# A change to a kernel

A Trainium2 kernel in raw Bass. Each change is traced through the code before it is run; then its result is given, and at the end why.

## The inputs

From the reference program:

~~~python
kernel_name = 'mk_seq_preln_d2_jaxref_r4_c2e89f'
~~~

The reference program's inputs, by name, type and shape:

~~~text
L0_attn_x: float32 [4, 1024, 256]
L0_attn_w_qkv: float32 [768, 256]
L0_attn_w_swiglu: float32 [512, 256]
L0_attn_w_out: float32 [256, 256]
L0_ffn_wqkv: float32 [2, 256, 1536]
L0_ffn_q_scale: float32 [2, 64]
L0_ffn_k_scale: float32 [2, 64]
L0_ffn_wo: float32 [2, 512, 256]
L0_ffn_ln_g: float32 [2, 256]
L0_ffn_ln_b: float32 [2, 256]
L0_ffn_w1: float32 [2, 256, 1364]
L0_ffn_b1: float32 [2, 1364]
L0_ffn_w2: float32 [2, 682, 256]
L0_ffn_b2: float32 [2, 256]
L1_attn_w_qkvw: float32 [256, 1024]
L1_attn_w_out: float32 [256, 256]
L1_ffn_w_gate: float32 [704, 256]
L1_ffn_w_up: float32 [704, 256]
L1_ffn_w_down: float32 [256, 704]
~~~

## The kernel

This version passes the check below. Parts that the changes do not touch are left out, as marked.

~~~python
from contextlib import ExitStack
import numpy as np
import concourse.bass as bass
from concourse import mybir
F32 = mybir.dt.float32
BF16 = mybir.dt.bfloat16
I32 = mybir.dt.int32
ALU = mybir.AluOpType
ACT = mybir.ActivationFunctionType
AX_X = mybir.AxisListType.X
P = 128
B = 4
T = 8
D = 256
KD = D // P
HEADS, DH = 8, 64
INNER = HEADS * DH
HID = 682
HC = 6
LAYERS = 2
LN_EPS = 1e-5
RMS_EPS = 1.1920929e-07
G4, C4, D4 = 4, 16, 4
I4, R4 = 16, 64
GROUPS = 2 * G4
RING_D = (("q", 0), ("q", 2), ("v", 3), ("q", 4), ("q", 6))
RING_P = (("v", 0), ("q", 1), ("v", 1), ("v", 2), ("q", 3), ("v", 4), ("v", 5), ("q", 5), ("v", 6), ("v", 7), ("q", 7))
QK_D, QK_P = [u for x, u in RING_D if x == "q"], [u for x, u in RING_P if x == "q"]
PV_D, PV_P = [u for x, u in RING_D if x == "v"], [u for x, u in RING_P if x == "v"]
FF = 704
QB = 16
MASKED = -1e30
MAGIC = 1.5 * 2.0 ** 22
EXPONENT = 0x7F800000
TIES_DOWN = 1.0 - 2.0 ** -24
# ... lines 36 to 38 left out
ARENA = 28160
def ordinal(t, s, lag=0, per=1, done=0):
    if isinstance(t, int) and B * t + s - lag < 0:
        return None
    return t * (B * per) + ((s - lag) * per + done)
def wait(eng, sem, value):
    if value is not None:
        eng.wait_ge(sem, value)
def hold(eng, sem, value, held):
    wait(eng, sem, value)
    eng.sem_inc(held, 1)
def back(t, s, n):
    return t + (s - n) // B, (s - n) % B
# ... lines 52 to 64 left out
def valid(t, s):
    return not isinstance(t, int) or 0 <= t < T
def at_least(n, least):
    return not isinstance(n, int) or n >= least
def build(nc, io):
    with ExitStack() as ctx:
        def sb(name, shape, dt=F32):
            return ctx.enter_context(nc.sbuf_tensor(name, shape, dt))
        def sem(name):
            return ctx.enter_context(nc.semaphore(name))
        bank = [ctx.enter_context(nc.psum_tensor(f"bank{i}", [P, 512], F32)) for i in range(8)]
        X = sb("X", [P, T, B, D])
        F = sb("F", [P, 2, T, B, D])
# ... lines 78 to 85 left out
            def take(*shape):
                nonlocal at
                n = int(np.prod(shape))
                v = arena[:, at:at + n]
                at += n
                assert at <= ARENA, at
                if len(shape) == 1:
                    return v
                names = "abcdef"[:len(shape)]
                return v.rearrange(f"p ({' '.join(names)}) -> p {' '.join(names)}",
                                   **{k: m for k, m in zip(names, shape)})
# ... lines 97 to 111 left out
        hs = take(B, D)
# ... lines 113 to 116 left out
        s2_hT = take(2, P)
# ... lines 118 to 141 left out
        XG = X[:].rearrange("p (q b h) g d -> p q b h g d", q=2, b=2)
        QK = F[:].rearrange("p two t s d -> p (two t s d)").rearrange("p (i g z e) -> p i g z e", i=I4, g=G4, z=4)
# ... lines 144 to 162 left out
        s2_in = [sem(f"s2_in{s}") for s in range(B)]
        (s2_hps, s2_hT_ok, s2_q, s2_k, s2_v, s2_sq, s2_vr, s2_rot, s2_ss, s2_mx, s2_rn, s2_add, s2_qk) = (
            sem(f"s2_{x}") for x in ("hps", "hT", "q", "k", "v", "sq", "vr", "rot", "ss", "mx", "rn", "add", "qk"))
# ... lines 166 to 168 left out
        (s3_in, s3_st, s3_mv, s3_ve, s3_rs, s3_hn_ok, s3_hps, s3_hT_ok, s3_ag, s3_gg, s3_hh, s3_y, s3_b2, s3_f) = (
            sem(f"s3_{x}") for x in ("in", "st", "mv", "ve", "rs", "hn", "hps", "hT", "ag", "gg", "hh", "y", "b2", "f"))
# ... lines 171 to 185 left out
        def product4(n, u):
            if u in QK_D:
                return prodD, RING_D.index(("q", u)) % 2, (s4_qD, 4 * n + (QK_D.index(u) + 1))
            return prodP, RING_P.index(("q", u)) % 2, (s4_qP, 4 * n + (QK_P.index(u) + 1))
        def value4(n, u):
            if u in PV_D:
                return prodD, RING_D.index(("v", u)) % 2, (s4_vD, len(PV_D) * n + (PV_D.index(u) + 1))
            return prodP, RING_P.index(("v", u)) % 2, (s4_vP, len(PV_P) * n + (PV_P.index(u) + 1))
        def used4(ring, n, A, V, k):
            def before(at, A, V):
                return [x for x in ring[:at] if (A if x[0] == "q" else V) and (ring.index(x) - k) % 2 == 0]
            mine, step = before(k, A, V), n
            if not mine:
                if isinstance(n, int) and n == 0:
                    return None
                mine, step = before(len(ring), True, not isinstance(n, int) or n > 1), n - 1
            kind, u = mine[-1]
            return (s4_s, 8 * step + (u + 1)) if kind == "q" else (s4_o, 8 * step + (u + 1 - 8))
        def products_qk(eng, ring, prod, ready, n, A, V, u):
            use = used4(ring, n, A, V, ring.index(("q", u)))
            if use is not None:
                hold(eng, *use, held)
            at, I, pos = ring.index(("q", u)) % 2, slice(2 * u, 2 * u + 2), n % G4
            eng.tensor_tensor(prod[:, at], QK[:, I, pos, 0].unsqueeze(2).broadcast_to([P, 2, I4, 64]),
                              QK[:, :, pos, 1].unsqueeze(1).broadcast_to([P, 2, I4, 64]), ALU.mult).then_inc(ready, 1)
        def products_pv(eng, ring, prod, ready, n, A, V, u):
            use = used4(ring, n, A, V, ring.index(("v", u)))
            if use is not None:
                eng.wait_ge(*use)
            hold(eng, s4_e, 8 * (n - 1) + (u + 1), held)
            at, pos = ring.index(("v", u)) % 2, (n - 1) % G4
            for i in range(2):
                ins = eng.tensor_tensor(prod[:, at, i].rearrange("p j (c d) -> p j c d", d=D4),
                                        sc4[:, 2 * u + i].unsqueeze(3).broadcast_to([P, I4, C4, D4]),
                                        QK[:, :, pos, 2].rearrange("p j (c d) -> p j c d", d=D4), ALU.mult)
            ins.then_inc(ready, 1)
        block = ctx.enter_context(nc.Block())
        @block.sync
        def _(sp):
# ... lines 225 to 234 left out
            def attention_weights(l):
                for dst, src in ((wqkv, io["wqkv"][l]), (wo, io["wo"][l]), (qks, io["qks"][l]), (rotA, io["rotA"]),
                                 (rotB, io["rotB"])):
                    sp.dma_start(dst, src).then_inc(lw_in, 16)
            def mlp_weights(l):
                for dst, src in ((w1, "w1"), (w2, "w2"), (lng, "ln"), (b1s, "b1"), (b2s, "b2")):
                    sp.dma_start(dst, io[src][l]).then_inc(mw_in, 16)
            def stage(l, t, s):
                if not (isinstance(t, int) and t == 0):
                    sp.wait_ge(s2_hps, ordinal(t, s, B, done=1) + l * (B * T))
                sp.dma_start(hs[:, s, 0:P], F0[:, t, s, 0:P]).then_inc(s2_in[s], 16)
                sp.dma_start(hs[1:P, s, P:D], F0[0:P - 1, t, s, P:D]).then_inc(s2_in[s], 16)
                prev = io["zero"] if isinstance(t, int) and t == 0 else F0[P - 1:P, t - 1, s, P:D]
                sp.dma_start(hs[0:1, s, P:D], prev).then_inc(s2_in[s], 16)
            def stage3(l, t):
                if not (isinstance(t, int) and t == 0):
                    sp.wait_ge(s3_hn_ok, t + l * T)
                sp.dma_start(hs[:, :, 0:P], F1[:, t, :, 0:P]).then_inc(s3_in, 16)
                sp.dma_start(hs[1:P, :, P:D], F1[0:P - 1, t, :, P:D]).then_inc(s3_in, 16)
                if isinstance(t, int) and t == 0:
                    for s in range(B):
                        sp.dma_start(hs[0:1, s, P:D], io["zero"]).then_inc(s3_in, 16)
                else:
                    for s in range(B):
                        sp.dma_start(hs[0:1, s, P:D], F1[P - 1:P, t - 1, s, P:D]).then_inc(s3_in, 16)
            attention_weights(0)
            mlp_weights(0)
            for l in range(LAYERS):
                if l == 0:
                    sp.wait_ge(s1_f, B)
                else:
                    sp.wait_ge(s3_hn_ok, l * T)
                    sp.wait_ge(s3_f, (l - 1) * T + 2)
                for s in range(B):
                    stage(l, 0, s)
                if l > 0:
                    sp.wait_ge(s3_f, l * T + 1)
                    mlp_weights(l)
                if l == 0:
                    sp.wait_ge(s1_f, B * T)
                with sp.Fori(1, T) as t:
                    for s in range(B):
                        stage(l, t, s)
                sp.wait_ge(s2_hps, (l + 1) * (B * T))
                sp.wait_ge(s2_f, l * (B * T) + B)
                stage3(l, 0)
# ... lines 281 to 304 left out
        def _(pe):
            pe.wait_ge(c_in, 32)
            pe.wait_ge(w1_in, 48)
            pe.wait_ge(c_pool, 1)
            def turn(dst, src):
                pe.transpose(dst[:, 0:P], src[:, 0:P], ident[:])
                return pe.transpose(dst[:, P:D], src[:, P:D], ident[:])
            def s1(t, s):
# ... lines 313 to 315 left out
                if valid(a, b):
                    wait(pe, s1_y_ok, ordinal(a, b, done=1))
                    turn(bank[6], s1_y).then_inc(s1_yps, 1)
                if valid(e, f):
                    wait(pe, s1_kv, ordinal(e, f, done=1))
# ... lines 321 to 326 left out
                if valid(a, b):
                    wait(pe, s1_yT_ok, ordinal(a, b, done=1))
                    wait(pe, s1_sg_ok, ordinal(c, d, done=1) if valid(c, d) else None)
                    for k in range(KD):
                        mm = pe.matmul(bank[5][:], s1_yT[:, k], s1_wug[:, k], start=k == 0, stop=k == KD - 1)
                    mm.then_inc(s1_ug, 1)
                if valid(c, d):
                    wait(pe, s1_sg_ok, ordinal(c, d, done=1))
                    turn(bank[7], s1_sg).then_inc(s1_sps, 1)
                a, b = back(t, s, 2)
                if valid(a, b):
                    wait(pe, s1_hn_ok, ordinal(a, b, done=1))
                    turn(bank[6], s1_hn[:, b % 2]).then_inc(s1_hps, 1)
                if valid(c, d):
                    wait(pe, s1_sT_ok, ordinal(c, d, done=1))
# ... lines 342 to 352 left out
            def s2(l, t, s):
                L = l * (B * T)
                m = back(t, s, 4)
                o = back(t, s, 5)
                n = back(t, s, 2)
                d = back(t, s, 3)
                def scores(p):
                    sl = bank[4 + p % 2][:].rearrange("p (h k) -> p h k", h=2)
                    a, b = m
                    if p >= 2:
                        pe.wait_ge(s2_p, ordinal(a, b, per=4, done=p - 1) + L * 4)
                    v = 0 if isinstance(a, int) and a == 0 else 2 - a % 2
                    pe.matmul(sl, identb[:], maskb[:, v].unsqueeze(1).broadcast_to([P, 2, 2 * P]),
                              start=True, stop=False, skip_group_check=True)
                    for h in range(2):
                        mm = pe.matmul(sl[:, h], qT[:, p, h], kT[:, b, p],
                                       start=False, stop=h == 1, skip_group_check=True)
                    mm.then_inc(s2_s, 1)
                def turn_p(p):
                    a, b = m
                    pe.wait_ge(s2_p, ordinal(a, b, per=4, done=p + 1) + L * 4)
                    w = ordinal(a, b, per=4, done=p)
                    if not (isinstance(a, int) and a == 0 and b == 0 and p == 0):
                        pe.wait_ge(s2_pT, w + L * 4)
                    for j in range(4):
                        mm = pe.transpose(bank[6][:, j * P:(j + 1) * P],
                                          pr[:, p % 2, j // 2, (j % 2) * P:(j % 2 + 1) * P], ident[:])
                    mm.then_inc(s2_pps, 1)
                def values(p):
                    a, b = m
                    pe.wait_ge(s2_pT, ordinal(a, b, per=4, done=p + 1) + L * 4)
                    for h in range(2):
                        c = (2 * p + h) * DH
                        for k in range(2):
                            mm = pe.matmul(bank[7][:, c:c + DH], pT[:, p % 2, 2 * h + k], vr[:, b, k, c:c + DH],
                                           start=k == 0, stop=k == 1)
                    if p == 3:
                        mm.then_inc(s2_o, 1)
                def project(dst, lo, event):
                    for k in range(KD):
                        mm = pe.matmul(dst[:], s2_hT[:, k], wqkv[:, k, lo:lo + 512], start=k == 0, stop=k == KD - 1)
                    mm.then_inc(event, 1)
                def turn_qk(lo, event):
                    for j in range(4):
                        mm = pe.transpose(bank[3][:, j * P:(j + 1) * P], qkA[:, d[1] % 2, lo + j * P:lo + (j + 1) * P], ident[:])
                    mm.then_inc(event, 1)
                if valid(*m):
                    pe.wait_ge(s2_kT, ordinal(*m, done=1) + L)
                    scores(0)
                if valid(*o):
                    pe.wait_ge(s2_on, ordinal(*o, done=1) + L)
                    for j in range(4):
                        mm = pe.transpose(bank[3][:, j * P:(j + 1) * P], on[:, j * P:(j + 1) * P], ident[:])
                    mm.then_inc(s2_ops, 1)
                if valid(*m):
                    scores(1)
                if valid(*n):
                    pe.wait_ge(s2_in[n[1]], (n[0] + l * T) * 48 + 48)
                    if valid(*o):
                        pe.wait_ge(s2_oT, ordinal(*o, done=1) + L)
                    turn(bank[3], hs[:, n[1]]).then_inc(s2_hps, 1)
                if valid(*o):
                    pe.wait_ge(s2_oT, ordinal(*o, done=1) + L)
                    for k in range(4):
                        mm = pe.matmul(bank[7][:, 0:D], oT[:, k], wo[:, k], start=k == 0, stop=k == 3)
                    mm.then_inc(s2_y, 1)
                if valid(*n):
                    pe.wait_ge(s2_hT_ok, ordinal(*n, done=1) + L)
                    if not (isinstance(n[0], int) and n == (0, 0)):
                        pe.wait_ge(s2_rot, ordinal(*n) + L)
                    project(bank[0], 0, s2_q)
                if valid(*m):
                    turn_p(0)
                    scores(2)
                if valid(*n):
                    project(bank[1], INNER, s2_k)
                if valid(*m):
                    if valid(*o):
                        pe.wait_ge(s2_f, ordinal(*o, done=1) + L)
                    values(0)
                    turn_p(1)
                    scores(3)
                if valid(*d):
                    pe.wait_ge(s2_qk, ordinal(*d, done=1) + L)
                    turn_qk(0, s2_qps)
                if valid(*n):
                    if not (isinstance(n[0], int) and n == (0, 0)):
                        pe.wait_ge(s2_vr, ordinal(*n) + L)
                    project(bank[2], 2 * INNER, s2_v)
                if valid(*m):
                    values(1)
                    turn_p(2)
                if valid(*d):
                    pe.wait_ge(s2_qT, ordinal(*d, done=1) + L)
                    turn_qk(INNER, s2_kps)
                if valid(*m):
                    values(2)
                    turn_p(3)
                    values(3)
            def turn3(l, t):
                pe.wait_ge(s3_hn_ok, t + (l * T + 1))
                for k in range(KD):
                    for s in range(B):
                        mm = pe.transpose(bank[k][:, s * P:(s + 1) * P], s3_hn[:, s, k * P:(k + 1) * P], ident[:])
                mm.then_inc(s3_hps, 1)
            def s3(l, t, last):
                def hidden(j):
                    n = min(P, HID - j * P)
                    for half in range(2):
                        for k in range(KD):
                            c = half * HID + j * P
                            mm = pe.matmul(bank[2 + 2 * (j % 2) + half][0:n, :], w1[:, k, c:c + n], s3_hT[:, k],
                                           start=k == 0, stop=k == KD - 1)
                    mm.then_inc(s3_ag, 1)
                def down(j):
                    n = min(P, HID - j * P)
                    pe.wait_ge(s3_hh, (t + l * T) * HC + (j + 1))
                    for s in range(B):
                        o = bank[6 + s // 2][:, (s % 2) * D:(s % 2 + 1) * D]
                        mm = pe.matmul(o, hh[0:n, j, s * P:(s + 1) * P], w2[0:n, j], start=j == 0 and s % 2 == 0,
                                       stop=j == HC - 1, skip_group_check=True)
                    if j == HC - 1:
                        mm.then_inc(s3_y, 1)
# ... lines 476 to 478 left out
                for j in range(HC):
                    if j == 0 and not (isinstance(t, int) and t == 0):
                        pe.wait_ge(s3_f, t + (l * T + 1))
                    down(j) if j < HC - 2 else None
                    if j + 2 < HC:
                        hidden(j + 2)
# ... lines 485 to 499 left out
            def turn4(t):
                pe.wait_ge(s4_h, t + 1)
                if t >= 2:
                    pe.wait_ge(s4_hT, t - 1)
                for s in range(B):
                    mm = turn(bank[2 * (t % 2) + s // 2][:, (s % 2) * D:(s % 2 + 1) * D], h4[:, s])
                mm.then_inc(s4_hps, 1)
            def project4(m, v):
                if at_least(8 * m + v, 2):
                    pe.wait_ge(s4_wq, 8 * m + (v - 1))
                pos = m % G4
                q = 0 if isinstance(m, int) and m < G4 else 1
                cols = slice(256 * pos, 256 * pos + 256) if isinstance(m, int) else bass.ds(pos * 256, 256)
                for h in range(2):
                    for k in range(KD):
                        mm = pe.matmul(bank[6 + v % 2][:, h * 256:(h + 1) * 256],
                                       hT4[:, q, k, 2 * v + h].rearrange("p a b -> p (a b)"), w4[:, k, cols],
                                       start=k == 0, stop=k == KD - 1)
                mm.then_inc(s4_w, 1)
            def sums4(n, u):
                src, at, ready = product4(n, u)
                pe.wait_ge(*ready)
                if at_least(8 * n + u, 2):
                    pe.wait_ge(s4_sub, 8 * n + (u - 1))
                by_d = src[:, at].rearrange("p i j (c d) -> p d (i j c)", d=D4)
                for d in range(D4):
                    mm = pe.matmul(bank[u % 2][:], ident[:], by_d[:, d], start=d == 0, stop=d == D4 - 1)
                mm.then_inc(s4_s, 1)
            def turn_o(n):
                hold(pe, s4_ow, n + 1, held)
                if at_least(n, 1):
                    hold(pe, s4_x, 2 * n, held)
                for a in range(8):
                    mm = pe.transpose(bank[4 + a // 4][:, (a % 4) * P:(a % 4 + 1) * P],
                                      ow4[:, a].rearrange("p h e -> p (h e)"), ident[:])
                mm.then_inc(s4_ops, 1)
            def out4(n, half):
                pe.wait_ge(s4_oT, n + 1)
                lanes = slice(64 * half, 64 * half + 64)
                for bb in range(2):
                    for r in range(4):
                        mm = pe.matmul(bank[4 + half][:, bb * D:(bb + 1) * D],
                                       oT4[lanes, r, bb].rearrange("p i r -> p (i r)"), wo4[lanes, r],
                                       start=r == 0, stop=r == 3)
                mm.then_inc(s4_y, 1)
# ... lines 545 to 596 left out
            def s5(t, s):
# ... lines 598 to 621 left out
                if valid(e, f):
                    wait(pe, s5_xq, ordinal(e, f, done=1))
                    if valid(a, b):
                        wait(pe, s5_hbT, ordinal(a, b, done=1))
                    turn(bank[6], xq5[:, f % 2]).then_inc(s5_xps, 1)
                if valid(a, b):
                    wait(pe, s5_haT, ordinal(a, b, done=1))
# ... lines 629 to 633 left out
        def _(act):
            def s1(t, s):
                c, d = back(t, s, 5)
                if valid(c, d):
                    wait(act, s1_yps, ordinal(c, d, done=1))
                    act.copy(s1_yT, bank[6][:, 0:D].rearrange("p (k n) -> p k n", k=2)).then_inc(s1_yT_ok, 1)
                a, b = back(t, s, 3)
                if valid(a, b):
# ... lines 642 to 651 left out
                if valid(a, b):
                    wait(act, s1_sps, ordinal(a, b, done=1))
                    act.copy(s1_sT, bank[7][:, 0:D].rearrange("p (k n) -> p k n", k=2)).then_inc(s1_sT_ok, 1)
                a, b = back(t, s, 2)
                if valid(a, b):
                    wait(act, s1_hps, ordinal(a, b, done=1))
                    act.copy(s1_hT, bank[6][:, 0:D].rearrange("p (k n) -> p k n", k=2)).then_inc(s1_hT_ok, 1)
                    wait(act, s1_qkv, ordinal(a, b, done=1))
                    for j in range(2):
                        i = act.activation(s1_sq[:, j], bank[2 * (b % 2)][:, j * D:(j + 1) * D], ACT.Square,
                                           scale=1.0 / 16.0, accum_out=ss[:, b % 2, j:j + 1])
                    i.then_inc(s1_ss, 1)
            tiles(act, 8, s1)
            def s2(l, t, s):
                L = l * (B * T)
                m, o, n, d = back(t, s, 4), back(t, s, 5), back(t, s, 2), back(t, s, 3)
                def softmax(p):
                    a, b = m
                    act.wait_ge(s2_max, ordinal(a, b, per=4, done=p + 1) + L * 4)
                    if not (isinstance(a, int) and a == 0 and b == 0 and p < 2):
                        act.wait_ge(s2_pps, ordinal(a, b, per=4, done=p - 1) + L * 4)
                    if p == 0 and not (isinstance(a, int) and a == 0 and b < 2):
                        act.wait_ge(s2_rsm, ordinal(a, b, 2, done=1) + L)
                    for h in range(2):
                        i = act.activation(pr[:, p % 2, h], bank[4 + p % 2][:, h * 2 * P:(h + 1) * 2 * P], ACT.Exp,
                                           bias=nmx[:, p % 2, h:h + 1], accum_out=sm[:, b % 2, 2 * p + h:2 * p + h + 1])
                    i.then_inc(s2_p, 1)
                if valid(*o):
                    act.wait_ge(s2_ops, ordinal(*o, done=1) + L)
                    act.copy(oT, bank[3][:].rearrange("p (k n) -> p k n", k=4)).then_inc(s2_oT, 1)
                if valid(*n):
                    act.wait_ge(s2_hps, ordinal(*n, done=1) + L)
                    act.copy(s2_hT, bank[3][:, 0:D].rearrange("p (k n) -> p k n", k=2)).then_inc(s2_hT_ok, 1)
                if valid(*m):
                    softmax(0)
                    softmax(1)
                    softmax(2)
                if valid(*n):
                    act.wait_ge(s2_k, ordinal(*n, done=1) + L)
                    if not (isinstance(n[0], int) and n == (0, 0)):
                        act.wait_ge(s2_add, ordinal(*n) + L)
                    act.activation(sq[:, 0:INNER], bank[0][:], ACT.Square)
                    act.activation(sq[:, INNER:2 * INNER], bank[1][:], ACT.Square).then_inc(s2_sq, 1)
                if valid(*d):
                    act.wait_ge(s2_qps, ordinal(*d, done=1) + L)
                    for h in range(2):
                        i = act.copy(qT[h * DH:(h + 1) * DH, :, h],
                                     bank[3][h * DH:(h + 1) * DH, :].rearrange("p (k n) -> p k n", k=4))
                    i.then_inc(s2_qT, 1)
                if valid(*m):
                    softmax(3)
                if valid(*n):
                    a, b = n
                    act.wait_ge(s2_v, ordinal(a, b, done=1) + L)
                    act.copy(vr[:, b, a % 2, :], bank[2][:]).then_inc(s2_vr, 1)
                if valid(*d):
                    a, b = d
                    act.wait_ge(s2_kps, ordinal(a, b, done=1) + L)
                    act.copy(kT[:, b, :, bass.ds((a % 2) * P, P)] if not isinstance(a, int)
                             else kT[:, b, :, (a % 2) * P:(a % 2 + 1) * P],
                             bank[3][:].rearrange("p (k n) -> p k n", k=4)).then_inc(s2_kT, 1)
            def turn3(l, t):
                act.wait_ge(s3_hps, t + (l * T + 1))
                if isinstance(t, int) and t == 0:
                    act.wait_ge(mw_in, 80 * l + 80)
                for k in range(KD):
                    i = act.activation(s3_hT[:, k], bank[k][:], ACT.Identity, scale=lng[:, 0, k:k + 1],
                                       bias=lng[:, 1, k:k + 1])
                i.then_inc(s3_hT_ok, 1)
            def s3(l, t, last):
                for j in range(HC):
                    n = min(P, HID - j * P)
                    act.wait_ge(s3_ag, (t + l * T) * HC + (j + 1))
                    if j >= 2 or not (isinstance(t, int) and t == 0):
                        act.wait_ge(s3_hh, (t + l * T) * HC + (j - 1))
                    act.activation(gg[0:n, j % 2], bank[3 + 2 * (j % 2)][0:n, :], ACT.Gelu,
                                   bias=b1s[0:n, 1, j:j + 1]).then_inc(s3_gg, 1)
                if not last:
                    turn3(l, t + 1)
# ... lines 731 to 736 left out
            def turn4(t):
                act.wait_ge(s4_hps, t + 1)
                for s in range(B):
                    i = act.copy(hT4[:, s // 2, :, 2 * t:2 * t + 2, s % 2],
                                 bank[2 * (t % 2) + s // 2][:, (s % 2) * D:(s % 2 + 1) * D].rearrange(
                                     "p (k i r) -> p k i r", k=KD, i=2))
                i.then_inc(s4_hT, 1)
            def keep4(m, v):
                act.wait_ge(s4_w, 8 * m + (v + 1))
                if at_least(m, G4):
                    act.wait_ge(s4_ow, m - (G4 - 1))
                act.copy(QK[:, 2 * v:2 * v + 2, m % G4].rearrange("p i z e -> p i (z e)"),
                         bank[6 + v % 2][:].rearrange("p (i e) -> p i e", i=2)).then_inc(s4_wq, 1)
            def exp4(n, u):
                act.wait_ge(s4_sub, 8 * n + (u + 1))
                I = slice(2 * u, 2 * u + 2)
                act.activation(sc4[:, I], sc4[:, I], ACT.Exp, scale=float(D4) ** -0.5).then_inc(s4_e, 1)
# ... lines 754 to 785 left out
            for dst, src, rows, cols in weights5:
                for r in range(0, rows, P):
                    for c in range(0, cols, P):
                        h, w = min(P, rows - r), min(P, cols - c)
                        act.wait_ge(s5_wps, n + 1)
                        act.copy(dst[0:w, c // P, r:r + h], banks5[n % 4][0:w, 0:h]).then_inc(s5_wT, 1)
                        n += 1
            s4(GROUPS + 1, A=False, V=False, C=True, W=False)
            def s5(t, s):
                a, b = back(t, s, 5)
                if valid(a, b):
                    wait(act, s5_hbps, ordinal(a, b, done=1))
                    wait(act, s5_y, ordinal(a, b, 1, done=1))
                    act.copy(hT5[:, 4], bank[6][:, D:D + P])
                    act.copy(hT5[0:FF - 5 * P, 5], bank[6][0:FF - 5 * P, D + P:D + 2 * P]).then_inc(s5_hbT, 1)
                    wait(act, s5_haps, ordinal(a, b, done=1))
                    act.copy(hT5[:, 0:4], bank[7][:].rearrange("p (j n) -> p j n", j=4)).then_inc(s5_haT, 1)
                a, b = back(t, s, 2)
                if valid(a, b):
                    wait(act, s5_xps, ordinal(a, b, done=1))
                    act.copy(xT5, bank[6][:, 0:D].rearrange("p (k n) -> p k n", k=2)).then_inc(s5_xT, 1)
                c, d = back(t, s, 3)
                if valid(c, d):
# ... lines 809 to 815 left out
        def _(dve):
            def s1(t, s):
# ... lines 818 to 827 left out
                if valid(a, b):
                    wait(dve, s1_cum, ordinal(a, b, done=1))
                    dve.tensor_scalar(s1_den, bank[4][:, 0:D], 1e-6, None, ALU.add).then_inc(s1_d, 1)
                    wait(dve, s1_d, ordinal(a, b, per=3, done=1))
                    dve.scalar_tensor_tensor(s1_den, s1_e[:, b % 2], 1.0, s1_den, ALU.add, ALU.mult).then_inc(s1_d, 1)
                    wait(dve, s1_d, ordinal(a, b, per=3, done=2))
                    dve.reciprocal(s1_rec, s1_den).then_inc(s1_d, 1)
                    wait(dve, s1_d, ordinal(a, b, per=3, done=3))
                    dve.tensor_tensor(s1_y, bank[4][:, D:2 * D], s1_rec, ALU.mult).then_inc(s1_y_ok, 1)
                if valid(t, s):
# ... lines 838 to 866 left out
                a, b = back(t, s, 8)
                if valid(a, b):
                    wait(dve, s1_rs2, ordinal(a, b, done=1))
                    dve.tensor_scalar(F0[:, a, b], X[:, a, b], mv2[:, b % 2, 0:1], rs2[:, b % 2, 1:2],
                                      ALU.subtract, ALU.mult).then_inc(s1_f, 1)
            tiles(dve, 8, s1)
            dve.sem_inc(s3_f, 1)
            def s2(l, t, s):
                L = l * (B * T)
                m, o, n = back(t, s, 4), back(t, s, 5), back(t, s, 2)
                def maximum(p):
                    a, b = m
                    dve.wait_ge(s2_s, ordinal(a, b, per=4, done=p + 1) + L * 4)
                    if not (isinstance(a, int) and a == 0 and b == 0 and p < 2):
                        dve.wait_ge(s2_p, ordinal(a, b, per=4, done=p - 1) + L * 4)
                    dve.tensor_reduce(nmx[:, p % 2], bank[4 + p % 2][:].rearrange("p (h k) -> p h k", h=2), AX_X,
                                      ALU.max, negate=True).then_inc(s2_max, 1)
                def keep_p(p):
                    a, b = m
                    dve.wait_ge(s2_pps, ordinal(a, b, per=4, done=p + 1) + L * 4)
                    dve.tensor_copy(pT[:, p % 2], bank[6][:].rearrange("p (j n) -> p j n", j=4)).then_inc(s2_pT, 1)
                if valid(*o):
                    a, b = o
                    dve.wait_ge(s2_p, ordinal(a, b, per=4, done=4) + L * 4)
                    dve.reciprocal(rsm, sm[:, b % 2]).then_inc(s2_rsm, 1)
                    dve.wait_ge(s2_rsm, ordinal(a, b, done=1) + L)
                    dve.wait_ge(s2_o, ordinal(a, b, done=1) + L)
                    dve.tensor_tensor(on.rearrange("p (h d) -> p h d", h=HEADS),
                                      bank[7][:].rearrange("p (h d) -> p h d", h=HEADS),
                                      rsm.unsqueeze(2).broadcast_to([P, HEADS, DH]), ALU.mult).then_inc(s2_on, 1)
                if valid(*m):
                    maximum(0)
                    maximum(1)
                if valid(*o):
                    a, b = o
                    dve.wait_ge(s2_y, ordinal(a, b, done=1) + L)
                    dve.tensor_tensor(F1[:, a, b], bank[7][:, 0:D], F0[:, a, b], ALU.add).then_inc(s2_f, 1)
                if valid(*m):
                    keep_p(0)
                    maximum(2)
                    keep_p(1)
                    maximum(3)
                if valid(*n):
                    a, b = n
                    dve.wait_ge(s2_sq, ordinal(a, b, done=1) + L)
                    if not (isinstance(a, int) and a == 0 and b < 2):
                        dve.wait_ge(s2_kps, ordinal(a, b, 2, done=1) + L)
                    for j in range(2):
                        i = dve.tensor_tensor(
                            qkA[:, b % 2, j * INNER:(j + 1) * INNER].rearrange("p (h d) -> p h d", d=DH),
                            bank[j][:].rearrange("p (h d) -> p h d", d=DH),
                            rotA[:, a, j].unsqueeze(1).broadcast_to([P, HEADS, DH]), ALU.mult)
                    dve.tensor_reduce(hss[:, b % 2], sq.rearrange("p (h d) -> p h d", d=DH), AX_X,
# ... lines 920 to 922 left out
                if valid(*n):
                    a, b = n
                    dve.wait_ge(s2_ss, ordinal(a, b, done=1) + L)
                    for j in range(2):
# ... lines 927 to 930 left out
                        for z in range(2):
                            i = dve.tensor_tensor(dst[:, :, z], src[:, :, 1 - z], tab[:, :, z], ALU.mult)
                    i.then_inc(s2_rot, 1)
                if valid(*m):
                    keep_p(3)
            def norm3(l, t):
                dve.wait_ge(s3_in, (t + l * T) * 96 + 96)
                for s in range(B):
                    for k in range(2):
                        i = dve.bn_stats(st3[:, s, 6 * k:6 * k + 6], hs[:, s, k * P:(k + 1) * P])
                i.then_inc(s3_st, 1)
                hold(dve, s3_st, t + (l * T + 1), held)
# ... lines 943 to 945 left out
                dve.wait_ge(s3_rs, t + (l * T + 1))
                if not (isinstance(t, int) and t == 0):
                    dve.wait_ge(s3_hps, t + l * T)
                for s in range(B):
                    i = dve.tensor_scalar(s3_hn[:, s], hs[:, s], mv3[:, s, 0:1], rs3[:, s, 1:2], ALU.subtract, ALU.mult)
                i.then_inc(s3_hn_ok, 1)
            def weights_a(n):
                dve.wait_ge(w5_in, 16 * n + 16)
                dve.tensor_reduce(w5_sc, w5_raw.rearrange("p (n q) -> p n q", q=QB), AX_X, ALU.max,
                                  apply_absolute_value=True).then_inc(s5_w, 1)
            def weights_b(n):
                dve.wait_ge(s5_w, 8 * n + 1)
                dve.tensor_scalar(w5_sc, w5_sc, 1.0 / 6.0, 1e-12, ALU.mult, ALU.max).then_inc(s5_w, 1)
            def weights_c(n):
                dve.wait_ge(s5_w, 8 * n + 2)
                dve.reciprocal(w5_is, w5_sc).then_inc(s5_w, 1)
            def weights_d(n):
                dve.wait_ge(s5_w, 8 * n + 3)
                dve.tensor_scalar(w5_is, w5_is, TIES_DOWN, None, ALU.mult).then_inc(s5_w, 1)
            def weights_e(n):
                dve.wait_ge(s5_w, 8 * n + 4)
                dve.tensor_tensor(w5_n.rearrange("p (n q) -> p n q", q=QB), w5_raw.rearrange("p (n q) -> p n q", q=QB),
                                  w5_is.unsqueeze(2).broadcast_to([P, W5B, QB]), ALU.mult).then_inc(s5_w, 1)
            def weights_f(n):
                dve.wait_ge(s5_w, 8 * n + 5)
                dve.tensor_scalar(w5_p.bitcast(I32), w5_n.bitcast(I32), EXPONENT, None, ALU.bitwise_and).then_inc(s5_w, 1)
            def weights_g(n):
                dve.wait_ge(s5_w, 8 * n + 6)
                dve.tensor_scalar(w5_p, w5_p, 1.0, MAGIC, ALU.max, ALU.mult).then_inc(s5_w, 1)
            def weights_h(n):
                dve.wait_ge(s5_w, 8 * n + 7)
                dve.tensor_tensor(w5_n, w5_n, w5_p, ALU.add).then_inc(s5_w, 1)
            WEIGHTS = ((), (), (weights_a, weights_b), (weights_c, weights_d, weights_e), (weights_f, weights_g),
                       (weights_h,))
            def s3(l, t, last):
# ... lines 981 to 994 left out
                for h in range(2):
                    i = dve.tensor_tensor(F0[:, t, 2 * h:2 * h + 2], bank[6 + h][:].rearrange("p (s d) -> p s d", s=2),
                                          F0[:, t, 2 * h:2 * h + 2], ALU.add)
                i.then_inc(s3_f, 1)
            with dve.Fori(0, LAYERS) as l:
                dve.wait_ge(rot_ok, l + 1)
# ... lines 1001 to 1004 left out
                s3(l, T - 1, True)
            dve.wait_ge(s3_f, LAYERS * T + 1)
            for t in range(T):
                dve.tensor_tensor(X[:, t], X[:, t], F0[:, t], ALU.add).then_inc(s4_x2, 1)
# ... lines 1009 to 1037 left out
            def max4(n, u):
                dve.wait_ge(s4_s, 8 * n + (u + 1))
                dve.tensor_reduce(mx4[:, 2 * u:2 * u + 2], bank[u % 2][:].rearrange(
                    "p (i j c) -> p i c j", i=2, j=I4), AX_X, ALU.max).then_inc(s4_max, 1)
            def sub4(n, u, V):
                dve.wait_ge(s4_max, 8 * n + (u + 1))
                if V:
                    dve.wait_ge(*value4(n - 1, u)[2])
                    dve.wait_ge(s4_sum, 4 * (n - 1) + (u // 2 + 1))
                dve.tensor_tensor(sc4[:, 2 * u:2 * u + 2], bank[u % 2][:].rearrange("p (i j c) -> p i j c", i=2, j=I4),
                                  mx4[:, 2 * u:2 * u + 2].unsqueeze(2).broadcast_to([P, 2, I4, C4]),
                                  ALU.subtract).then_inc(s4_sub, 1)
            def values4(m, u):
                dve.wait_ge(*value4(m, u)[2])
                src, at, _ = value4(m, u)
                dve.tensor_reduce(o4[:, (2 * u) % 8:(2 * u) % 8 + 2, u // 4], src[:, at].rearrange("p i j e -> p i e j"),
                                  AX_X, ALU.add).then_inc(s4_o, 1)
            def total4(m, z):
                dve.wait_ge(s4_e, 8 * m + (2 * z + 2))
                dve.tensor_reduce(sm4[:, (4 * z) % 8:(4 * z) % 8 + 4, z // 2],
                                  sc4[:, 4 * z:4 * z + 4].rearrange("p i j c -> p i c j"), AX_X,
                                  ALU.add).then_inc(s4_sum, 1)
            def add4(m, half):
                dve.wait_ge(s4_y, 2 * m + (half + 1))
                xs = XG[:, m // G4, :, half, m % G4]
                dve.tensor_tensor(xs, bank[4 + half][:].rearrange("p (b d) -> p b d", b=2), xs, ALU.add).then_inc(s4_x, 1)
# ... lines 1064 to 1176 left out
            class Chain:
                def __init__(self, a, b, x, n, pw, scale, inverse, nb, events, scaled):
                    self.a, self.b, self.n, self.pw, self.nb = a, b, n, pw, nb
                    self.blocks = x.rearrange("p (n q) -> p n q", q=QB)
                    self.scale, self.inverse, self.scaled = scale[:, b % 2], inverse[:, b % 2], scaled
                    self.mx, self.sc, self.nn, self.p, self.r = events
                def on(self, event, per, done):
                    wait(dve, event, ordinal(self.a, self.b, per=per, done=done))
                def free(self):
                    wait(dve, self.scaled, ordinal(self.a, self.b, 1, done=1))
# ... lines 1187 to 1224 left out
            def last4():
                s4(GROUPS + 1, A=False, V=False, C=True)
                dve.wait_ge(s4_x, 2 * GROUPS)
# ... lines 1228 to 1230 left out
        def _(pool):
# ... lines 1232 to 1237 left out
            def s1(t, s):
# ... lines 1239 to 1241 left out
                    def chained(i):
                        nonlocal k
                        k += 1
                        i.then_inc(s1_ve, 1)
                        hold(pool, s1_ve, ordinal(t, s, per=6, done=k), held)
# ... lines 1247 to 1266 left out
                if valid(a, b):
                    hold(pool, s1_ss, ordinal(a, b, done=1), held)
                    pool.tensor_scalar(rr[:, b % 2], ss[:, b % 2], RMS_EPS, None, ALU.add).then_inc(s1_re, 1)
                    wait(pool, s1_re, ordinal(a, b, per=2, done=1))
                    pool.tensor_tensor(rr[:, b % 2], rr[:, b % 2], mhalf[:, 0:2], ALU.pow).then_inc(s1_re, 1)
                    hold(pool, s1_re, ordinal(a, b, per=2, done=2), held)
# ... lines 1273 to 1284 left out
            def s2(l, t, s):
                L = l * (B * T)
                n = back(t, s, 2)
                if valid(*n):
                    a, b = n
                    pool.wait_ge(s2_rot, ordinal(a, b, done=1) + L)
                    pool.tensor_tensor(qkA[:, b % 2], qkA[:, b % 2], qkB, ALU.add).then_inc(s2_add, 1)
                    hold(pool, s2_ss, ordinal(a, b, done=1) + L, held)
# ... lines 1293 to 1301 left out
            def norm3(l, t):
                hold(pool, s3_mv, t + (l * T + 1), held)
                pool.tensor_scalar(rs3[:, :, 0], mv3[:, :, 1], LN_EPS, None, ALU.add).then_inc(s3_ve, 1)
                pool.wait_ge(s3_ve, t + (l * T + 1))
                pool.tensor_tensor(rs3[:, :, 1], rs3[:, :, 0], mhalf[:, 0:B], ALU.pow).then_inc(s3_rs, 1)
            def s3(l, t, last):
                pool.tensor_tensor(F0[:, t], F1[:, t], b2s.unsqueeze(1).broadcast_to([P, B, D]),
                                   ALU.add).then_inc(s3_b2, 1)
                if not last:
                    norm3(l, t + 1)
                if not isinstance(t, int):
                    n = t + (l * (T - 2) - 1)
                    pool.wait_ge(s5_w, 8 * n + 8)
                    pool.tensor_tensor(w5_n, w5_n, w5_p, ALU.subtract).then_inc(s5_ws, 1)
                    pool.wait_ge(s5_ws, n + 1)
                    pool.tensor_tensor(w5_q.rearrange("p (n q) -> p n q", q=QB), w5_n.rearrange("p (n q) -> p n q", q=QB),
                                       w5_sc.unsqueeze(2).broadcast_to([P, W5B, QB]), ALU.mult).then_inc(s5_wq, 1)
# ... lines 1319 to 1337 left out
            def s4(n, A, V):
                if A:
                    hold(pool, s4_wq, 8 * n + 8, held)
                for kind, u in RING_P:
                    if kind == "q" and A:
                        products_qk(pool, RING_P, prodP, s4_qP, n, A, V, u)
                    if kind == "v" and V:
                        products_pv(pool, RING_P, prodP, s4_vP, n, A, V, u)
# ... lines 1346 to 1352 left out
            def s5(t, s):
# ... lines 1354 to 1358 left out
                for d, src, pw, dst, sc, nb, r_ev, q_ev, ps_ev in (
# ... lines 1360 to 1362 left out
                    if valid(a, b):
                        wait(pool, r_ev, ordinal(a, b, per=2, done=1))
                        pool.tensor_tensor(src, src, pw, ALU.subtract).then_inc(r_ev, 1)
                        wait(pool, r_ev, ordinal(a, b, per=2, done=2))
                        wait(pool, ps_ev, ordinal(a, b, 2, done=1))
                        pool.tensor_tensor(dst[:, b % 2].rearrange("p (n q) -> p n q", q=QB),
# ... lines 1369 to 1371 left out
_OUTS = [((4, 1024, 256), "float32")]
def chunks(a, n=P):
    rows, cols = a.shape[-2:]
    k = -(-rows // n)
    a = np.pad(a, [(0, 0)] * (a.ndim - 2) + [(0, k * n - rows), (0, 0)])
    return np.swapaxes(a.reshape(*a.shape[:-2], k, n, cols), -3, -2)
def constants():
# ... lines 1379 to 1381 left out
    ang = np.tile(t[:, None] * inv[None], (1, 2)).astype(np.float32)
    base = ((half + 0.4 * DH) / (1.4 * DH)).astype(np.float32)
    power = ((t - T * P // 2) / 64.0).astype(np.float32)
    scale = np.tile(base[None].astype(np.float64) ** power[:, None], (1, 2))
# ... lines 1386 to 1391 left out
    own, before = np.where(k <= q, 0.0, MASKED), np.where(k >= q, 0.0, MASKED)
# ... lines 1393 to 1416 left out
def kernel(**inputs):
# ... lines 1418 to 1422 left out
    for name, a in {**layout(given), **constants()}.items():
        a = np.ascontiguousarray(a)
        arrays[f"in_{name}"] = a
        io[name] = nc.dram_tensor(f"in_{name}", a.shape, mybir.dt.from_np(a.dtype), kind="ExternalInput").ap()
    io["out"] = nc.dram_tensor("out_0", _OUTS[0][0], F32, kind="ExternalOutput").ap()
    io["w5_quantised"] = nc.dram_tensor("w5_quantised", (P, W5), F32, kind="Internal").ap()
# ... lines 1429 to 1432 left out
~~~

## The check

Each version is built for the chip and then run in the instruction-level simulator with its race detector on. The run must end, and the outputs must be finite and agree with the reference within bounds. A version can fail by a data race, a semaphore race, a deadlock, NaN or inf, wrong values, a read of memory that it has not written, or a refusal by the build. The simulator fills memory that was never written with NaN and refuses most reads of bytes that still belong to an earlier tile.

## Change 1, to the kernel above

~~~diff
--- before.py
+++ after.py
@@ -371,6 +371,8 @@
                 def turn_p(p):
                     a, b = m
                     pe.wait_ge(s2_p, ordinal(a, b, per=4, done=p + 1) + L * 4)
+                    if p == 0 and valid(*n):
+                        pe.wait_ge(s2_hT_ok, ordinal(*n, done=1) + L)
                     w = ordinal(a, b, per=4, done=p)
                     if not (isinstance(a, int) and a == 0 and b == 0 and p == 0):
                         pe.wait_ge(s2_pT, w + L * 4)
@@ -379,7 +381,7 @@
                                           pr[:, p % 2, j // 2, (j % 2) * P:(j % 2 + 1) * P], ident[:])
                     mm.then_inc(s2_pps, 1)
                 def values(p):
-                    a, b = m
+                    a, b = m if p < 3 else o
                     pe.wait_ge(s2_pT, ordinal(a, b, per=4, done=p + 1) + L * 4)
                     for h in range(2):
                         c = (2 * p + h) * DH
@@ -400,27 +402,29 @@
                     pe.wait_ge(s2_kT, ordinal(*m, done=1) + L)
                     scores(0)
                 if valid(*o):
+                    values(3)
+                if valid(*n):
+                    pe.wait_ge(s2_in[n[1]], (n[0] + l * T) * 48 + 48)
+                    if valid(*o):
+                        pe.wait_ge(s2_pT, ordinal(*o, per=4, done=4) + L * 4)
+                    turn(bank[6], hs[:, n[1]]).then_inc(s2_hps, 1)
+                if valid(*m):
+                    scores(1)
+                if valid(*o):
                     pe.wait_ge(s2_on, ordinal(*o, done=1) + L)
                     for j in range(4):
                         mm = pe.transpose(bank[3][:, j * P:(j + 1) * P], on[:, j * P:(j + 1) * P], ident[:])
                     mm.then_inc(s2_ops, 1)
-                if valid(*m):
-                    scores(1)
                 if valid(*n):
-                    pe.wait_ge(s2_in[n[1]], (n[0] + l * T) * 48 + 48)
-                    if valid(*o):
-                        pe.wait_ge(s2_oT, ordinal(*o, done=1) + L)
-                    turn(bank[3], hs[:, n[1]]).then_inc(s2_hps, 1)
+                    pe.wait_ge(s2_hT_ok, ordinal(*n, done=1) + L)
+                    if not (isinstance(n[0], int) and n == (0, 0)):
+                        pe.wait_ge(s2_rot, ordinal(*n) + L)
+                    project(bank[0], 0, s2_q)
                 if valid(*o):
                     pe.wait_ge(s2_oT, ordinal(*o, done=1) + L)
                     for k in range(4):
                         mm = pe.matmul(bank[7][:, 0:D], oT[:, k], wo[:, k], start=k == 0, stop=k == 3)
                     mm.then_inc(s2_y, 1)
-                if valid(*n):
-                    pe.wait_ge(s2_hT_ok, ordinal(*n, done=1) + L)
-                    if not (isinstance(n[0], int) and n == (0, 0)):
-                        pe.wait_ge(s2_rot, ordinal(*n) + L)
-                    project(bank[0], 0, s2_q)
                 if valid(*m):
                     turn_p(0)
                     scores(2)
@@ -435,20 +439,19 @@
                 if valid(*d):
                     pe.wait_ge(s2_qk, ordinal(*d, done=1) + L)
                     turn_qk(0, s2_qps)
+                if valid(*m):
+                    values(1)
+                    turn_p(2)
                 if valid(*n):
                     if not (isinstance(n[0], int) and n == (0, 0)):
                         pe.wait_ge(s2_vr, ordinal(*n) + L)
                     project(bank[2], 2 * INNER, s2_v)
-                if valid(*m):
-                    values(1)
-                    turn_p(2)
                 if valid(*d):
                     pe.wait_ge(s2_qT, ordinal(*d, done=1) + L)
                     turn_qk(INNER, s2_kps)
                 if valid(*m):
                     values(2)
                     turn_p(3)
-                    values(3)
             def turn3(l, t):
                 pe.wait_ge(s3_hn_ok, t + (l * T + 1))
                 for k in range(KD):
@@ -676,12 +679,12 @@
                         i = act.activation(pr[:, p % 2, h], bank[4 + p % 2][:, h * 2 * P:(h + 1) * 2 * P], ACT.Exp,
                                            bias=nmx[:, p % 2, h:h + 1], accum_out=sm[:, b % 2, 2 * p + h:2 * p + h + 1])
                     i.then_inc(s2_p, 1)
+                if valid(*n):
+                    act.wait_ge(s2_hps, ordinal(*n, done=1) + L)
+                    act.copy(s2_hT, bank[6][:, 0:D].rearrange("p (k n) -> p k n", k=2)).then_inc(s2_hT_ok, 1)
                 if valid(*o):
                     act.wait_ge(s2_ops, ordinal(*o, done=1) + L)
                     act.copy(oT, bank[3][:].rearrange("p (k n) -> p k n", k=4)).then_inc(s2_oT, 1)
-                if valid(*n):
-                    act.wait_ge(s2_hps, ordinal(*n, done=1) + L)
-                    act.copy(s2_hT, bank[3][:, 0:D].rearrange("p (k n) -> p k n", k=2)).then_inc(s2_hT_ok, 1)
                 if valid(*m):
                     softmax(0)
                     softmax(1)
@@ -885,6 +888,8 @@
                     a, b = m
                     dve.wait_ge(s2_pps, ordinal(a, b, per=4, done=p + 1) + L * 4)
                     dve.tensor_copy(pT[:, p % 2], bank[6][:].rearrange("p (j n) -> p j n", j=4)).then_inc(s2_pT, 1)
+                if valid(*m):
+                    maximum(0)
                 if valid(*o):
                     a, b = o
                     dve.wait_ge(s2_p, ordinal(a, b, per=4, done=4) + L * 4)
@@ -895,7 +900,6 @@
                                       bank[7][:].rearrange("p (h d) -> p h d", h=HEADS),
                                       rsm.unsqueeze(2).broadcast_to([P, HEADS, DH]), ALU.mult).then_inc(s2_on, 1)
                 if valid(*m):
-                    maximum(0)
                     maximum(1)
                 if valid(*o):
                     a, b = o
~~~

### Trace

1. Hunks in order.
- `turn_p`: for p == 0 with n valid, adds a wait on `s2_hT_ok`.
- `values`: p == 3 takes its tile from `o`, not `m` (`pT`, `vr`, bank 7).
- PE head: `values(3)` for `o` comes right after `scores(0)`. The `hs` transpose goes from bank 3 to bank 6, guarded by `s2_pT` of `o`. `scores(1)`, the `on` transposes and the q projection are reordered.
- PE tail: `values(1)`/`turn_p(2)` go before the v projection, and the old `values(3)` leaves.
- ACT: the `s2_hT` copy reads bank 6 and precedes the `oT` copy.
- DVE: `maximum(0)` goes ahead of the `rsm`/`on` work.

2. Does the deferred `values(3)` meet its tile? At linear step i, m = i-4, o = i-5, n = i-2. Tile 0 does `turn_p(3)` at i=4 and `values(3)` at i=5, waiting for `s2_pT` at 4*0+4 = 4. `pT[:, 1]` is next written by `keep_p(1)` of tile 1, which needs the `s2_pps` of a `turn_p(1)` issued after `values(3)`. The Trainium skill's TensorE page has matmuls completing in program order, so that closes. `vr[:, b]` of tile i-5 is rewritten for tile i-1, at step i+1, after a later `s2_v`. The last tile is still covered where `o` is valid, which the existing `on` work also requires.

3. Bank 7: `s2_o` is raised after `values(3)`; DVE waits for it before `on`; PE waits for `s2_on` before the transposes and later writes `bank[7][:, 0:D]`. The next `values(0)` waits for `s2_f`. Each head's columns are complete before another start flag, and a start clears bits, not data. Closed.

4. Is there a cycle? DVE's `maximum(0)` needs `scores(0)`, issued before `values(3)`. `values(3)` needs `keep_p(3)` from DVE's previous step. ACT's hT copy needs `s2_hps`, issued before `s2_ops`; PE then waits for `s2_hT_ok`, and for `s2_oT` later. Neither ACT nor DVE has to pass a wait that PE raises only afterwards. No cycle.

5. Bank 3: `on` transposes at step i overwrite the kT source of tile i-4. PE has already done `pe.wait_ge(s2_kT, ordinal(*m, done=1) + L)`, or did so a step earlier in the drain. `turn_qk(0)` follows the `s2_oT` wait. Closed.

6. Bank 6 in steady state: the `hs` transpose waits for all four `s2_pT` of `o`, so DVE's `keep_p(3)` has read the bank. `turn_p(0)` waits for `s2_hT_ok`, so ACT has read it. At i=2,3,4 `o` is invalid, but the previous step's q projection already waited for its own `s2_hT_ok`. Closed inside one layer.

7. Bank 6 on entering layer 1: who read it last? In `s3`, `down` fills bank 6, raises `s3_y`, and DVE reads `bank[6 + h][:]` into F0, then `i.then_inc(s3_f, 1)`. At l=1, i=2, n=(0,0) and `o` is invalid, so the new `s2_pT` wait is skipped. The remaining wait is `s2_in[0]` at (0+8)*48+48 = 432.

8. Does 432 imply the last MLP read? SP issues `stage(1, 0, s)` after `s3_hn_ok` >= 8 and `s3_f` >= (1-1)*8+2 = 2. The initial `dve.sem_inc(s3_f, 1)` counts one, so 2 means only t=0 is finished. The wait for `s3_f` at 9, all eight MLP steps, stands after those four stages. `s3_hn_ok` = 8 is the normalisation of t=7, before its `down`. So 432 can be reached while t=7 is still in the MLP.

9. PE then ends t=7's `down(5)` and, by the printed code, can write bank 6 with `turn(bank[6], hs[:, n[1]])` while DVE reads it. No printed PE wait carries `s3_f` = 9 first: the one in `s3` precedes `down(0)` and, for t=7, asks only for 8. The old bank 3 was safe: its GELU reader precedes `s3_hh`, which `down` awaits. Old first uses of bank 6 came after `s2_p`, which follows `s2_max`, in DVE order after the MLP. The skill's PSUM page says TensorE writing against VectorE reading one bank and quadrant is a collision. PE lines 485 to 499, which may hold the layer entry, are left out.

10. First fault: an unordered bank 6 write at the start of layer 1 against DVE's final MLP read. The forecast is a data race, subject only to an unprinted wait; no deadlock or wrong indexing was found elsewhere.

Verdict before the run: it fails with a data race (chance of passing: 21 in 100).

### Result

The version failed with a data race.

~~~text
PsumBankConflict: PSUM bank conflict (core 0): PE WRITE(bank6) and the earlier DVE READ(bank6) both use PSUM bank 6, partitions 0-31, and nothing orders them: the earlier instruction is DVE instruction #1295 and engine PE is only synchronized with DVE instructions through #1294.
Prior Instruction I-6951 : DVE TensorTensor wait:S[s3_b2]>=R[DVE_tmp_6947] out=[dt.float32@F_set+7168:[[16384, 128], [1, 512]]] in=[dt.float32@bank6_set:[[512, 128], [1, 512]], dt.float32@F_set+7168:[[16384, 128], [1, 512]]] op=AluOpType.add 
Current Instruction I-896 :  PE Matmult wait:S[s2_in0]>=R[PE_tmp_893] out=[dt.float32@bank6_set:[[512, 128], [1, 128]]] in=[dt.float32@ident_set:[[128, 128], [1, 128]], dt.float32@arena_set+8888:[[28160, 128], [1, 128]]] start_tensor_calc=True stop_tensor_calc=True is_transpose=True tile_size=(128, 128) tile_position=(0, 0) 
~~~

## Trying a fix

Steps 7 to 9 found this fault: PE instruction I-896, waiting only on `s2_in0`, writes bank 6 without order after DVE #1295 (I-6951), the final `s3_f` addition. A repair can supply `s3_f` at `l * T + 1` before layer entry's first `hs` transpose.

~~~diff
--- before.py
+++ after.py
@@ -408,4 +408,6 @@
                     if valid(*o):
                         pe.wait_ge(s2_pT, ordinal(*o, per=4, done=4) + L * 4)
+                    elif isinstance(n[0], int) and n == (0, 0):
+                        pe.wait_ge(s3_f, l * T + 1)
                     turn(bank[6], hs[:, n[1]]).then_inc(s2_hps, 1)
                 if valid(*m):
~~~

The value is 1 in layer 0, supplied by DVE's initial increment, and 9 in layer 1, supplied after both final bank reads. All PE work needed for 9 is issued earlier, so no cycle appears. DVE raises `s3_f` in order, so later increments follow the counted ones. Later bank 6 writes are covered by `s2_hT_ok` or `s2_pT`. The remaining risk is a fault in left-out layer entry code that the first race hid. Chance of passing: 87 in 100.

The patched version passed the check.

The run confirms that the patch cures the fault; it was not run on a chip. The try calls I-6951 "the final `s3_f` addition", but it is the h = 0 addition, and the increment sits on h = 1 behind it. Given up is any overlap of the first `hs` transpose with both final additions. In layer 0 the wait for 1 asks only for `dve.sem_inc(s3_f, 1)`, which stands behind DVE's stage 1, and no printed bank 6 reader needs that.

## Why change 1 failed

The PSUM page's rule decides it: two engines on one bank and quadrant need an order between them, a TensorE write against a VectorE read included. Before the change, `hs` went to bank 3, and bank 6 waited for `turn_p(0)`, behind `s2_p`. A chip would be harmed if the two accesses overlap: the page reports `PSUM_COLLISION` and wrong reads (not run).

The trace in hindsight. Steps 7 to 9 decided it: 432, the `s3_f` threshold of 2 and the final read on `s3_f` 9 all recount correctly.

Step 6 is false in one place: "At i=2,3,4 `o` is invalid, but the previous step's q projection already waited". At i=2 the previous n is -1, so no q projection ran in that layer; only i=3 and 4 are covered. Step 7 then treats i=2 itself, without naming the slip.

Steps 9 and 10 left open a possible wait in left-out lines; the result settles that no such order existed. The old bank 3 safety in step 9 rests partly on left-out lines between `s3_gg` and `s3_hh`. The pass of the patched version fits the forecast that no deadlock or wrong indexing lay behind the race.

To carry over. When a transpose or matmul moves to another PSUM bank, find the last access to that bank by another engine in the preceding phase for the first trip, where the steady-state guard may be skipped, and check that some wait before the new write follows that access's completion.
